# A change to a kernel

A Trainium2 kernel in raw Bass. Each change is traced through the code before it is run; then its result is given, and at the end why.

## The inputs

From the reference program:

~~~python
kernel_name = 'mk_gnn_preln_d2_gnn_r8_4a5d30'
~~~

The reference program's inputs, by name, type and shape:

~~~text
x: float32 [6250, 256]
src: int32 [106250]
dst: int32 [106250]
edge_attr_4: float32 [106250, 4]
edge_attr_8: float32 [106250, 8]
node_vec1: float32 [6250, 1]
L0_gnn_W_sc0: float32 [64, 64]
L0_gnn_W_sc1: float32 [64, 64]
L0_gnn_W_lin1_0: float32 [64, 64]
L0_gnn_W_lin1_1: float32 [64, 64]
L0_gnn_fc_w0: float32 [8, 64]
L0_gnn_fc_w1: float32 [64, 256]
L0_gnn_W_lin2_0: float32 [128, 64]
L0_gnn_W_lin2_1: float32 [128, 64]
L1_gnn_W0: float32 [256, 256]
L1_gnn_al0: float32 [4, 64]
L1_gnn_ar0: float32 [4, 64]
L1_gnn_b0: float32 [256]
L1_gnn_W1: float32 [256, 256]
L1_gnn_al1: float32 [4, 64]
L1_gnn_ar1: float32 [4, 64]
L1_gnn_b1: float32 [256]
~~~

## The kernel

This version passes the check below. Parts that the changes do not touch are left out, as marked.

~~~python
from contextlib import ExitStack
import concourse.bass as bass
from concourse import mybir
F32 = mybir.dt.float32
I32 = mybir.dt.int32
ACT = mybir.ActivationFunctionType
ALU = mybir.AluOpType
AX = mybir.AxisListType
P = 128
N = 6250
E = 106250
D = 256
MUL = 64
HEADS = 4
HF = D // HEADS
NBAS = 8
RN = 64
# ... lines 18 to 22 left out
NW = 128
# ... lines 24 to 50 left out
def allocate(nc, ctx, io):
# ... lines 52 to 54 left out
    def sb(name, shape, dt=F32):
        return ctx.enter_context(nc.sbuf_tensor(name, shape, dt))
# ... lines 57 to 67 left out
    m.nodes = sb("nodes", [P, 5 * NC])
# ... lines 69 to 112 left out
def setup_stage(nc, m):
    io = m.io
    with ExitStack() as ctx:
        def sb(name, shape, dt=F32):
            return ctx.enter_context(nc.sbuf_tensor(name, shape, dt))
        def sem(name):
            return m.sems.enter_context(nc.semaphore(name))
# ... lines 120 to 176 left out
        def _(sp):
# ... lines 178 to 190 left out
            for c in range(2):
                for half in range(2):
                    rows = slice(half * MUL, half * MUL + MUL)
                    at = half * MUL
                    scalar_part = c == 0 and half == 0
                    todo.append((m.lin1[rows, c, at:at + MUL], io["W_lin1_0" if scalar_part else "W_lin1_1"]))
                    todo.append((m.lin1[rows, c, 2 * MUL + at:2 * MUL + at + MUL],
# ... lines 198 to 267 left out
        def _(dve):
# ... lines 269 to 299 left out
            marks["rows"] = count[0]
# ... lines 301 to 336 left out
            marks["table"] = count[0]
# ... lines 338 to 352 left out
            assert (marks["first"], marks["rows"], marks["table"], marks["flags"]) == (
# ... lines 354 to 411 left out
def node_buffers(m):
# ... lines 413 to 423 left out
    b.rows = part(2 * ZW)
# ... lines 425 to 448 left out
def input_stage(nc, m):
    V = nc.vector
    with ExitStack() as ctx:
        def sem(name):
            return m.sems.enter_context(nc.semaphore("in_" + name))
        def ps(name, cols):
            return ctx.enter_context(nc.psum_tensor("in_" + name, [P, cols], F32))
# ... lines 456 to 459 left out
        s_go, s_bn, s_mv, s_sd, s_rs, s_nm, s_h, s_pT, s_hT, s_pO, s_rows, s_skip = [
            sem(n) for n in ("go", "bn", "mv", "sd", "rs", "nm", "h", "pT", "hT", "pO", "rows", "skip")]
# ... lines 462 to 466 left out
        def _(sp):
# ... lines 468 to 473 left out
            def store(n, r):
                u = r % 2
                sp.wait_ge(s_rows, n + 1)
                sp.dma_start(rows_of(m.h_rows, n), tile(b.rows[u])).then_inc(st_rows[u], 16)
# ... lines 478 to 512 left out
        def _(act):
# ... lines 514 to 526 left out
            def copy_hT(n, r):
                act.wait_ge(s_pT, n + 1)
                wait_slot(act, s_pO, n, 2)
                nc.scalar.copy(b.hT[r % 2], pT[r % 2][:]).then_inc(s_hT, 1)
            def rows(n, r):
                u = r % 2
                act.wait_ge(s_skip, n + 1)
                act.wait_ge(st_rows[u], slot_stored(n, u))
                for t in range(2):
                    zs = m.nvec[:, bass.ds(n * 2 + (NT + t), 1)]
                    ins = nc.scalar.activation(tile(b.rows[u])[:, t, :], pO[u][t][:, 0:D], ACT.Copy, scale=zs)
                ins.then_inc(s_rows, 1)
            in_order(act, (0, hidden), (-1, sd), (1, copy_hT), (2, rows))
        @block.tensor
        def _(pe):
# ... lines 542 to 550 left out
            def products(n, r):
                u = r % 2
                pe.wait_ge(s_hT, n + 1)
                wait_slot(pe, s_rows, n, 2)
                for t in range(2):
                    for c in range(2):
                        out = pO[u][t][:, :].rearrange("p (k f) -> p k f", k=2)[:, :, c * P:(c + 1) * P]
                        ins = nc.tensor.matmul(out, b.hT[u][:, c * PB + t * P:c * PB + (t + 1) * P],
                                               m.lin1[:, c, :], start=(c == 0), stop=True, skip_group_check=True)
                ins.then_inc(s_pO, 1)
            in_order(pe, (0, transposes), (1, products))
# ... lines 562 to 567 left out
STAGED = G + NB + 1
def stage_sources(nc, act, m, v, idx, idx_ready):
    g = load_group(act, m, v)
    nc.scalar.copy(idx, m.src[:, bass.ds(g * G, G)]).then_inc(idx_ready, 1)
    return g
def stage_places(nc, act, m, v, g, staged, columns, staged_ready):
    first = load_columns(act, m, v)
    minus_base = m.minus_base[:, bass.ds(v, 1)]
    nc.scalar.activation(staged[:, 0:G], m.dst[:, bass.ds(g * G, G)], ACT.Identity, bias=minus_base)
    nc.scalar.activation(staged[:, G:STAGED], m.first[:, bass.ds(g, 1), :].rearrange("p o k -> p (o k)"), ACT.Relu,
                         bias=minus_base)
    nc.scalar.copy(columns, m.pick_cols[:, bass.ds(first, NW)]).then_inc(staged_ready, 1)
def relative_places(V, rel, staged):
    places = staged[:, 0:G].rearrange("p (j t) -> p j t", j=NB)
    beyond = staged[:, G:G + NB].rearrange("p (j o) -> p j o", o=1).broadcast_to([P, NB, 2])
# ... lines 583 to 587 left out
def picked_nodes(V, pick, columns, staged):
    return V.tensor_scalar(pick, columns, staged[:, G + NB:STAGED], None, ALU.is_equal)
def conv_stage(nc, m):
    V = nc.vector
    UNIT = 4
    BLOCKS = 8
    with ExitStack() as ctx:
        def sem(name):
            return m.sems.enter_context(nc.semaphore("ce_" + name))
        free, free_nodes = [0], [4 * NC]
        def part(width, parts=P, slots=2):
            a = [m.scratch[0:parts, free[0] + u * width:free[0] + (u + 1) * width] for u in range(slots)]
            free[0] += slots * width
            assert free[0] <= SCRATCH
            return a
        def nodes_part(width, slots):
            a = [m.nodes[:, free_nodes[0] + u * width:free_nodes[0] + (u + 1) * width] for u in range(slots)]
            free_nodes[0] += slots * width
            assert free_nodes[0] <= 5 * NC
            return a
        xg = part(UNIT * D, slots=4)
        hots = part(G * 4 * TW)
        hidT = part(GE // 2)
        ea8 = part(GE // 2, 2 * NBAS, 1)[0]
        msg = nodes_part(UNIT * BLOCKS * MUL, 2)
        pick = nodes_part(NW, 2)
        sums = nodes_part(BLOCKS * MUL, 1)[0]
        hot = nodes_part(G * TW, 1)[0]
        columns = part(NW, slots=4)
        harmonics = part(4 * G, slots=4)
        staged = part(STAGED, slots=4)
        rel = part(G, slots=1)[0]
        idx = [a.bitcast(I32) for a in part(G, slots=4)]
        node = Mem()
        node.y = nodes_part(4 * PB, 1)[0]
        node.h = node.y[:, 0:2 * D]
        node.x = nodes_part(2 * D, 1)[0]
        node.hT = part(2 * PB, slots=1)[0]
        node.rows = part(2 * ZW, slots=1)[0]
        node.zero = part(1, slots=1)[0]
        node.stat, node.mv, node.sd, node.rs, node.nm = [part(w, slots=1)[0] for w in (12, 4, 2, 2, 2)]
        ps_w = [ctx.enter_context(nc.psum_tensor(f"ce_w{q}", [P, UNIT, 4, MUL], F32)) for q in range(2)]
        ps_hid = ctx.enter_context(nc.psum_tensor("ce_hid", [P, GE // 2], F32))
        ps_part = ctx.enter_context(nc.psum_tensor("ce_part", [P, BLOCKS * MUL], F32))
        ps_sum = ctx.enter_context(nc.psum_tensor("ce_sum", [P, 4, NW], F32))
        ps_node = ctx.enter_context(nc.psum_tensor("ce_node", [P, 512], F32))
        ea8_in = sem("ea8_in")
        x_in, y_in, s_pX, s_x1, s_bn, s_mv, s_sd, s_rs, s_nm, s_h, s_pT, s_hT, s_pZ, s_rows, st_x1, st_hT, st_rows, dve_go = [
            sem("node_" + n) for n in ("x_in", "y", "pX", "x1", "bn", "mv", "sd", "rs", "nm", "h", "pT", "hT", "pZ", "rows",
                                       "st_x1", "st_hT", "st_rows", "dve_go")]
        node_cols = chunks(m.nodes[:, 0:4 * NC], 4)
        got = [sem(f"gathered{u}") for u in range(4)]
        (sp_done, idx_ready, staged_ready, harmonics_ready, pool_go, hid_ps, hid_ready, w_ready, msg_ready, rel_ready, hot_ready,
         hots_ready, pick_ready, unit_summed, sums_ready, summed, added) = [
            sem(n) for n in ("sp_done", "idx_ready", "staged_ready", "harmonics_ready", "pool_go", "hid_ps", "hid_ready", "w_ready",
                             "msg_ready", "rel_ready", "hot_ready", "hots_ready", "pick_ready", "unit_summed",
                             "sums_ready", "summed", "added")]
        block = ctx.enter_context(nc.Block())
        @block.sync
        def _(sp):
            last_quad = load_last_quad(sp, m)
            def load(v):
                g = load_group(sp, m, v)
                sp.dma_start(ea8, m.io["ea8_t"][bass.ds(g * 2 * NBAS, 2 * NBAS), :]).then_inc(ea8_in, 16)
            def load_x(n, k):
                sp.wait_ge(s_h, k + 1)
                sp.wait_ge(st_x1, k * 16 + 16)
                sp.dma_start(tile(node.x), rows_of(m.x_skip, n)).then_inc(x_in, 16)
            def store_x1(n, k):
                sp.wait_ge(s_x1, k + 1)
                sp.dma_start(rows_of(m.x1_rows, n), tile(node.x)).then_inc(st_x1, 16)
            def store_hT(n, k):
                sp.wait_ge(s_hT, k + 1)
                sp.dma_start(m.hT[0][bass.ds(n, 1), :, :].rearrange("o p n -> (o p) n"), node.hT).then_inc(st_hT, 16)
            def store_rows(n, k):
                sp.wait_ge(s_rows, k * 2 + 4)
                sp.dma_start(rows_of(m.z_rows[0], n), tile(node.rows, ZW)).then_inc(st_rows, 16)
            slot = Mem()
            def step(quad, r, ahead):
                v = quad * 4 + r
                if r == 0:
                    slot.n = load_block(sp, m, quad)
                    load_x(slot.n, quad)
                if ahead >= 2:
                    sp.wait_ge(hid_ps, v + 2)
# ... lines 673 to 681 stand in the diff
                sp.sem_inc(st, 16)
            load(0)
            sp.wait_ge(hid_ps, 1)
            load(1)
            all_steps(sp, last_quad, step)
            first, lead = load_rest(sp, m, last_quad)
            with sp.Fori(first, REAL) as n:
                for part_of in (load_x, store_x1, store_hT, store_rows):
                    part_of(n, n + lead)
            sp.wait_ge(ea8_in, last_quad * 64 + 64).then_inc(sp_done, 1)
            for st in (st_x1, st_hT, st_rows):
                sp.wait_ge(st, (lead + REAL) * 16 + 16).then_inc(sp_done, 1)
        @block.scalar
        def _(act):
            last_quad = load_last_quad(act, m)
            def stage(v, r):
                g = stage_sources(nc, act, m, v, idx[r], idx_ready)
                stage_places(nc, act, m, v, g, staged[r], columns[r], staged_ready)
                nc.scalar.copy(harmonics[r], m.sh[:, bass.ds(g * (4 * G), 4 * G)]).then_inc(harmonics_ready, 1)
            def silu(v, u):
                act.wait_ge(hid_ps, v + 1)
                nc.scalar.activation(hidT[u], ps_hid[:, :], ACT.Silu, scale=NBAS ** -0.5).then_inc(hid_ready, 1)
            def deviation_of(k):
                act.wait_ge(s_mv, k + 1)
                var = node.mv.rearrange("p (t k) -> p t k", k=2)[:, :, 1]
                nc.scalar.activation(node.sd, var, ACT.Sqrt, bias=m.eps[:, 0:1]).then_inc(s_sd, 1)
            def hidden_state(k):
                act.wait_ge(s_nm, k + 1)
                for t in range(2):
                    ins = nc.scalar.activation(tile(node.h)[:, t, :], tile(node.x)[:, t, :], ACT.Relu,
                                               bias=node.nm[:, t:t + 1], scale=node.rs[:, t:t + 1])
                ins.then_inc(s_h, 1)
            def copy_hT(k):
                act.wait_ge(s_pT, k + 2)
                act.wait_ge(st_hT, k * 16 + 16)
                nc.scalar.copy(node.hT, ps_node[:, :]).then_inc(s_hT, 1)
            def rows(k, t):
                act.wait_ge(s_pZ, k * 2 + (t + 1))
                if t == 0:
                    act.wait_ge(st_rows, k * 16 + 16)
# ... lines 722 to 743 stand in the diff
            all_steps(act, last_quad, step)
            first, lead = load_rest(act, m, last_quad)
            with act.Fori(first, REAL) as n:
                k = n + lead
                deviation_of(k)
                hidden_state(k)
                copy_hT(k)
                rows(k, 0)
                rows(k, 1)
        @block.gpsimd
        def _(pool):
            last_quad = load_last_quad(pool, m)
            def step(quad, r, ahead):
                v = quad * 4 + r
                pool.wait_ge(idx_ready, v + 1).then_inc(pool_go, 1)
                for q in range(2):
                    u = (2 * r + q) % 4
                    pool.wait_ge(msg_ready, v * 2 + (q + 1)).then_inc(pool_go, 1)
                    for i in range(UNIT):
                        k = 2 * i + q
                        nc.gpsimd.indirect_dma_start(
                            xg[u][:, i * D:(i + 1) * D], None, m.h_rows,
                            bass.IndirectOffsetOnAxis(ap=idx[r][:, k:k + 1], axis=0)).then_inc(got[u], 16)
            all_steps(pool, last_quad, step)
        @block.tensor
        def _(pe):
            last_quad = load_last_quad(pe, m)
            def hidden(v):
                pe.wait_ge(ea8_in, v * 16 + 16)
                nc.tensor.matmul(ps_hid[:, :], m.fc0[:, :], ea8, start=True, stop=True).then_inc(hid_ps, 1)
            def weights(v, u, q):
                if q == 0:
                    pe.wait_ge(hid_ready, v + 1)
                pe.wait_ge(msg_ready, v * 2 + (q - 1 + UNIT))
                for a in range(2):
                    for half in range(2):
                        rows = slice(half * RN, half * RN + RN)
                        col = (2 * a + q) * P
                        ins = nc.tensor.matmul(ps_w[q][:, 2 * half + a, :, :].rearrange("p k f -> p (k f)"),
                                               hidT[u][rows, col:col + P], m.fc1[rows, :], start=True, stop=True)
                ins.then_inc(w_ready, 1)
            def tile_sums(v, u, q):
                pe.wait_ge(msg_ready, v * 2 + (q + 1 + UNIT))
                if q == 0:
                    pe.wait_ge(hots_ready, v + 1)
                    pe.wait_ge(sums_ready, v + 1)
                for c in range(4):
                    for j in range(NB):
                        k = 2 * j + q
                        blocks = msg[q][:, j * BLOCKS * MUL:(j + 1) * BLOCKS * MUL].rearrange("p (b f) -> p b f", b=BLOCKS)
                        out = ps_part[j * TW:(j + 1) * TW, :].rearrange("p (b f) -> p b f", b=BLOCKS)
                        at = (k * 4 + c) * TW
                        if c == 0:
                            here, these = out[:, 1:BLOCKS:2, :], blocks[:, 0:4, :]
                        else:
                            here, these = out[:, 0:2 * c + 1:2 * c, :], blocks[:, 3 + c:8:4 - c, :]
                        ins = nc.tensor.matmul(here, hots[u][:, at:at + TW], these,
                                               start=(q == 0 and c == 0), stop=(q == 1), skip_group_check=True)
                ins.then_inc(unit_summed, 1)
            def window_sums(v, u):
                pe.wait_ge(sums_ready, v + 2)
                pe.wait_ge(pick_ready, v + 1)
                pe.wait_ge(added, v + 2)
                for c in range(4):
                    ins = nc.tensor.matmul(ps_sum[:, c, :], sums[:, c * P:(c + 1) * P], pick[u],
                                           start=(c == 0), stop=True, skip_group_check=True)
                ins.then_inc(summed, 1)
            def outputs(k):
                y = chunks(node.y, 4)
                pe.wait_ge(y_in, k + 1)
                pe.wait_ge(s_rows, k * 2 + 2)
                for t in range(2):
                    out = ps_node[:, t * D:(t + 1) * D].rearrange("p (b f) -> p b f", b=4)
                    for c in range(4):
                        ins = nc.tensor.matmul(out[:, c, :], y[:, c, t * P:(t + 1) * P], m.lin2[:, min(c, 1), :],
                                               start=(t == 0 and c == 0), stop=True, skip_group_check=True)
                ins.then_inc(s_pX, 1)
            def transposes(k):
                h = tile(node.h)
                pe.wait_ge(s_h, k + 2)
                for c in range(2):
                    for t in range(2):
                        ins = nc.tensor.transpose(ps_node[:, c * PB + t * P:c * PB + (t + 1) * P],
                                                  h[:, t, c * P:(c + 1) * P], m.ident[:])
                ins.then_inc(s_pT, 1)
            def table(k, t):
                pe.wait_ge(s_hT, k + 1)
                if t == 1:
                    pe.wait_ge(s_rows, k * 2 + 3)
                for c in range(2):
                    ins = nc.tensor.matmul(ps_node[:, 0:ZW], node.hT[:, c * PB + t * P:c * PB + (t + 1) * P],
                                           m.wz[0][:, c, :], start=(c == 0), stop=(c == 1))
                ins.then_inc(s_pZ, 1)
            def step(quad, r, ahead):
                v = quad * 4 + r
                u = r % 2
                tile_sums(v, u, 0)
# ... lines 841 to 858 stand in the diff
            pe.sem_inc(s_rows, 2)
            hidden(0)
            weights(0, 0, 0)
            weights(0, 0, 1)
            all_steps(pe, last_quad, step)
            first, lead = load_rest(pe, m, last_quad)
            with pe.Fori(first, REAL) as n:
                k = n + lead
                outputs(k)
                transposes(k)
                table(k, 0)
                table(k, 1)
        @block.vector
        def _(dve):
            last_quad = load_last_quad(dve, m)
            def products(v, r, q, gathered):
                u = (2 * r + q) % 4
                x = xg[u].rearrange("p (i b f) -> p i b f", i=UNIT, b=4)
                out = msg[q].rearrange("p (i b f) -> p i b f", i=UNIT, b=BLOCKS)
                w = ps_w[q]
                dve.wait_ge(unit_summed, v * 2 + (q + 1))
                dve.wait_ge(w_ready, v * 2 + (q + 1))
                dve.wait_ge(got[u], gathered)
                V.tensor_tensor(out[:, :, 0:8:7, :], w[:, :, 0:2, :], x[:, :, 0:1, :].broadcast_to([P, UNIT, 2, MUL]), ALU.mult)
                for k in range(2):
                    ins = V.tensor_tensor(out[:, :, 1 + 3 * k:4 + 3 * k, :], w[:, :, 2 + k:3 + k, :].broadcast_to([P, UNIT, 3, MUL]),
                                          x[:, :, 1:4, :], ALU.mult)
                ins.then_inc(msg_ready, 1)
# ... lines 887 to 895 stand in the diff
                V.tensor_tensor(hots[r % 2].rearrange("p (k c n) -> p k c n", k=G, c=4),
                                hot.rearrange("p (k o n) -> p k o n", k=G, o=1).broadcast_to([P, G, 4, TW]),
                                harmonics[r].rearrange("p (k c o) -> p k c o", k=G, o=1).broadcast_to([P, G, 4, TW]),
                                ALU.mult).then_inc(hots_ready, 1)
            def add_window(v):
                base = load_base(dve, m, v)
                dve.wait_ge(summed, v + 2)
                dve.wait_ge(added, v + 2)
                cols = m.nodes[:, 0:4 * NC].rearrange("p (c n) -> p c n", c=4)[:, :, bass.ds(base, NW)]
                V.tensor_tensor(cols, cols, ps_sum[:, :, :], ALU.add).then_inc(added, 1)
            def fixed(n, k, windows):
                dve.wait_ge(s_pT, k + 1)
                dve.wait_ge(added, windows).then_inc(dve_go, 1)
                at = node_cols[:, :, bass.ds(n * PB, PB)]
                V.tensor_copy(chunks(node.y, 4), at).then_inc(y_in, 1)
                dve.wait_ge(y_in, k + 1).then_inc(dve_go, 1)
                V.tensor_copy(at[:, 0:3, :], node.zero.rearrange("p (c o) -> p c o", c=1).broadcast_to([P, 3, PB]))
            def state(n, k):
                x = tile(node.x)
                dve.wait_ge(x_in, k * 16 + 16)
                dve.wait_ge(s_pX, k + 1)
                for t in range(2):
                    zc = m.nvec[:, bass.ds(n * 2 + t, 1)]
                    V.scalar_tensor_tensor(x[:, t, 0:MUL], ps_node[:, t * D:t * D + MUL], zc, x[:, t, 0:MUL],
                                           ALU.mult, ALU.add)
                    ins = V.scalar_tensor_tensor(
                        x[:, t, MUL:D].rearrange("p (v c) -> p v c", c=3),
                        ps_node[:, t * D + MUL:(t + 1) * D].rearrange("p (c v) -> p v c", c=3), zc,
                        x[:, t, MUL:D].rearrange("p (v c) -> p v c", c=3), ALU.mult, ALU.add)
                ins.then_inc(s_x1, 1)
                dve.wait_ge(s_x1, k + 1)
                for t in range(2):
                    ins = V.bn_stats(node.stat[:, 6 * t:6 * t + 6], x[:, t, :])
                ins.then_inc(s_bn, 1)
                dve.wait_ge(s_bn, k + 1).then_inc(dve_go, 1)
                for t in range(2):
                    ins = V.bn_aggr(node.mv[:, 2 * t:2 * t + 2], node.stat[:, 6 * t:6 * t + 6])
                ins.then_inc(s_mv, 1)
            def scales(k):
                dve.wait_ge(s_sd, k + 1)
                V.reciprocal(node.rs, node.sd).then_inc(s_rs, 1)
                dve.wait_ge(s_rs, k + 1)
                mean = node.mv.rearrange("p (t k) -> p t k", k=2)[:, :, 0]
                V.scalar_tensor_tensor(node.nm, mean, -1.0, node.rs, ALU.mult, ALU.mult).then_inc(s_nm, 1)
            slot = Mem()
            def step(quad, r, ahead):
                v = quad * 4 + r
# ... lines 943 to 959 stand in the diff
            dve.sem_inc(s_pT, 1)
# ... lines 961 to 966 stand in the diff
            first, lead = load_rest(dve, m, last_quad)
            with dve.Fori(first, REAL) as n:
                k = n + lead
                fixed(n, k, last_quad * 4 + 6)
                state(n, k)
                scales(k)
def gat_stage(nc, m, layer):
    V = nc.vector
    with ExitStack() as ctx:
        def sem(name):
            return m.sems.enter_context(nc.semaphore(f"ge{layer}_" + name))
        def sb(name, shape, dt=F32):
            return ctx.enter_context(nc.sbuf_tensor(f"ge{layer}_" + name, shape, dt))
        def ps(name, shape):
            return ctx.enter_context(nc.psum_tensor(f"ge{layer}_" + name, shape, F32))
        free, free_scratch = [3 * NC], [0]
        def part(width, parts=P):
            a = m.nodes[0:parts, free[0]:free[0] + width]
            free[0] += width
            assert free[0] <= 5 * NC
            return a
        def scratch(width, parts=P):
            a = m.scratch[0:parts, free_scratch[0]:free_scratch[0] + width]
            free_scratch[0] += width
            assert free_scratch[0] <= SCRATCH
            return a
        zg = [part(G * ZW) for r in range(4)]
        hot = [scratch(G * TW) for r in range(4)]
        hots = scratch(G * HEADS * TW)
        hotT = scratch(2 * P)
        selT = scratch(NB * TW)
        pick = [scratch(NW) for u in range(2)]
        columns = [scratch(NW) for r in range(4)]
        staged = [scratch(STAGED) for r in range(4)]
        rel = scratch(G)
        idx = [scratch(G).bitcast(I32) for r in range(4)]
        erw = [scratch(HEADS) for r in range(4)]
        er4 = scratch(NB * HEADS)
        sums = scratch(D + HEADS)
        seg = [scratch(P + 1, LANES) for u in range(2)]
        run = [scratch(2 * LANES, 1) for u in range(2)]
        state = scratch(2 * LANES, 1)
        ends = scratch(2 * P, LANES)
        start_at = scratch(1, LANES)
        top = scratch(P, LANES)
        raw = scratch(TR)
        score = [scratch(LANES) for u in range(2)]
        diff = [scratch(LANES) for u in range(2)]
        ex = [scratch(LANES) for u in range(2)]
        node = Mem()
        node.x, node.h, node.hT, node.skip = [part(2 * PB) for _ in range(4)]
        node.rows = part(2 * ZW)
        node.den = part(PB, HEADS)
        node.zero = part(1)
        fd = [sb(f"fd{u}", [LANES, 1]) for u in range(2)]
        fac = [sb(f"fac{u}", [LANES, 1]) for u in range(2)]
        ps_eT = ps("eT", [LANES, 512])
        ps_hotT = ps("hotT", [P, 512])
        ps_er = ps("er", [P, 512])
        ps_node = ps("node", [P, 512])
        ps_runs = ps("runs", [P, 512])
        ps_part = ps("part", [P, 512])
        ps_sum = [ps(f"sum{u}", [P, 512]) for u in range(2)]
        FAC = 3 * NW
        eT = ps_eT[:, 0:P]
        lv = ps_runs[0:1, 0:2 * LANES]
        ini = ps_runs[0:LANES, 128:130]
        ps_max = ps_runs[:, 256:256 + LANES]
        ps_er4 = ps_hotT[:, 2 * P:2 * P + HEADS]
        (x_in, skip_in, s_max, s_den, s_pR, s_t, s_v, s_neg, s_ex, s_em, s_hT, s_pT, s_pZ, s_rows, st_hT, st_rows) = [
            sem("node_" + n) for n in ("x_in", "skip_in", "max", "den", "pR", "t", "v", "neg", "ex", "em", "hT", "pT", "pZ",
                                       "rows", "st_hT", "st_rows")]
        ROWS = 2 if layer == 0 else 1
        er_in = [sem(f"er_in{r}") for r in range(4)]
        seg_in = [sem(f"seg_in{u}") for u in range(2)]
        got = [sem(f"gathered{r}") for r in range(4)]
        (sp_done, pe_go, idx_ready, staged_ready, pool_go, rel_ready, hot_ready, pick_ready, hotT_ps, hotT_ready, er4_ps, er4_ready,
         er_ready, raw_ready, score_ready, eT_ready, ends_ready, lv_ready, state_ready, ini_ready, init_ready, fwd_ready,
         max_ready, maxT_ready, diff_ready, ex_ready, hots_ready, hots_act_ready, half_summed, part_summed, sums_ready, scaled,
         summed, added) = [
            sem(n) for n in ("sp_done", "pe_go", "idx_ready", "staged_ready", "pool_go", "rel_ready", "hot_ready", "pick_ready",
# ... lines 1048 to 1050 left out
                             "half_summed", "part_summed", "sums_ready", "scaled", "summed", "added")]
# ... lines 1052 to 1061 left out
        def _(sp):
# ... lines 1063 to 1079 left out
            def store_rows(n, k):
                sp.wait_ge(s_rows, k * ROWS + 2 * ROWS)
                if layer == 0:
                    sp.dma_start(rows_of(m.z_rows[1], n), tile(node.rows, ZW)).then_inc(st_rows, 16)
                else:
                    sp.dma_start(rows_of(m.io["out"], n), tile(node.rows)).then_inc(st_rows, 16)
# ... lines 1086 to 1090 left out
            def step(quad, r, ahead):
# ... lines 1092 to 1097 left out
                if ahead >= 4:
                    sp.wait_ge(er4_ps, v + 1)
                    load_er(v + 4, r)
                if ahead >= 2:
# ... lines 1102 to 1123 left out
        def _(act):
            last_quad = load_last_quad(act, m)
            def copy_hotT(v):
                act.wait_ge(hotT_ps, v + 1)
                nc.scalar.copy(hotT, ps_hotT[:, 0:2 * P]).then_inc(hotT_ready, 1)
# ... lines 1129 to 1135 left out
            def rows(k, t):
                act.wait_ge(s_pZ, k * 2 + (t + 1))
                if t == 0:
                    act.wait_ge(st_rows, k * 16 + 16)
                nc.scalar.copy(node.rows[:, t * ZW:(t + 1) * ZW], ps_node[:, 0:ZW]).then_inc(s_rows, 1)
            groups = [stage_sources(nc, act, m, r, idx[r], idx_ready) for r in range(4)]
            for r in range(4):
                stage_places(nc, act, m, r, groups[r], staged[r], columns[r], staged_ready)
            for v in range(2):
                copy_hotT(v)
            def step(quad, r, ahead):
# ... lines 1147 to 1151 left out
                if ahead >= 2:
                    copy_hotT(v + 2)
                if ahead >= 4:
# ... lines 1155 to 1164 left out
                nc.scalar.copy(sums, ps_part[:, 0:D + HEADS]).then_inc(sums_ready, 1)
                if r == 1:
                    exponential(quad)
                if r >= 2 and layer == 0:
                    rows(quad, r - 2)
                if ahead >= 4:
                    act.wait_ge(pick_ready, v + 1)
                    stage_places(nc, act, m, v + 4, group, staged[r], columns[r], staged_ready)
            all_steps(act, last_quad, step)
            first, lead = load_rest(act, m, last_quad)
            with act.Fori(first, REAL) as n:
                k = n + lead
                exponential(k)
                if layer == 0:
                    rows(k, 0)
                    rows(k, 1)
        @block.gpsimd
        def _(pool):
            last_quad = load_last_quad(pool, m)
            def step(quad, r, ahead):
# ... lines 1185 to 1195 left out
        def _(pe):
# ... lines 1197 to 1241 left out
            def tile_sums(v, r, q):
                pe.wait_ge(hots_ready, v * 2 + (q + 1))
                if q == 0:
                    pe.wait_ge(sums_ready, v + 1)
                else:
                    pe.wait_ge(hots_act_ready, v + 1)
                for h in range(HEADS):
                    for j in range(NB):
                        k = 2 * j + q
                        ins = nc.tensor.matmul(ps_part[j * TW:(j + 1) * TW, h * HF:(h + 1) * HF], weighted(k, h),
                                               zg[r][:, k * ZW + h * HF:k * ZW + (h + 1) * HF],
                                               start=(q == 0 and h == 0), stop=(q == 1), skip_group_check=True)
                for j in range(NB):
                    k = 2 * j + q
                    ins = nc.tensor.matmul(ps_part[j * TW:(j + 1) * TW, D:D + HEADS], one_hot(r, k),
                                           lanes(ex[r % 2])[:, k, :], start=False, stop=(q == 1), skip_group_check=True)
                return ins
            def window_sums(v, u):
                pe.wait_ge(sums_ready, v + 2)
                pe.wait_ge(pick_ready, v + 1)
                for c in range(2):
                    nc.tensor.matmul(ps_sum[u][:, c * NW:(c + 1) * NW], sums[:, c * P:(c + 1) * P], pick[u],
                                     start=False, stop=True, skip_group_check=True)
                nc.tensor.matmul(ps_sum[u][0:HEADS, 2 * NW:3 * NW], sums[:, D:D + HEADS], pick[u],
# ... lines 1266 to 1273 left out
            def table(k, t):
                pe.wait_ge(s_hT, k + 2)
                if t == 1:
                    pe.wait_ge(s_rows, k * 2 + 3)
                for c in range(2):
                    ins = nc.tensor.matmul(ps_node[:, 0:ZW], node.hT[:, c * PB + t * P:c * PB + (t + 1) * P],
                                           m.wz[1][:, c, :], start=(c == 0), stop=(c == 1))
                ins.then_inc(s_pZ, 1)
# ... lines 1282 to 1288 left out
            pe.sem_inc(sums_ready, 1)
# ... lines 1290 to 1304 left out
            def step(quad, r, ahead):
                v = quad * 4 + r
                u = r % 2
                if ahead >= 1:
                    line_up(v + 1)
                tile_sums(v, r, 0).then_inc(half_summed, 1)
                if ahead >= 1:
                    hand_back(v + 1)
                if ahead >= 2:
                    spread_er(v + 2)
                if ahead >= 3:
                    block_er(v + 3, (r + 3) % 4, quad * 16 + (16 if r == 0 else 32))
                tile_sums(v, r, 1).then_inc(part_summed, 1)
                if ahead >= 1:
# ... lines 1319 to 1321 left out
                if r >= 2 and layer == 0:
                    table(quad, r - 2)
                if r == 2 and layer == 1:
                    to_rows(quad)
                if ahead >= 3:
                    transpose_hot(v + 3, (r + 3) % 4)
                if ahead >= 2:
# ... lines 1329 to 1333 left out
            with pe.Fori(first, REAL) as n:
                k = n + lead
                spread(k)
                if layer == 0:
                    table(k, 0)
                    table(k, 1)
# ... lines 1340 to 1342 left out
        def _(dve):
# ... lines 1344 to 1346 left out
            def one_hots(v, r):
                dve.wait_ge(staged_ready, v + 1)
                relative_places(V, rel.rearrange("p (q j) -> p j q", j=NB), staged[r]).then_inc(rel_ready, 1)
                V.tensor_tensor(selT.rearrange("p (j n) -> p j n", j=NB),
                                m.drop[:, :].rearrange("p (o n) -> p o n", o=1).broadcast_to([P, NB, TW]),
                                staged[r][:, G:G + NB].rearrange("p (j o) -> p j o", o=1).broadcast_to([P, NB, TW]),
                                ALU.is_equal)
                dve.wait_ge(rel_ready, v + 1)
                one_hots_of(V, m, hot[r], rel).then_inc(hot_ready, 1)
            def node_picks(v, r):
                picked_nodes(V, pick[r % 2], columns[r], staged[r]).then_inc(pick_ready, 1)
# ... lines 1358 to 1363 left out
            def scores(v, r, gathered):
                dve.wait_ge(er_ready, v + 1)
                dve.wait_ge(got[r], gathered)
# ... lines 1367 to 1446 left out
            def output(k):
# ... lines 1448 to 1450 left out
                V.tensor_tensor(node.rows[:, 0:2 * D], ps_node[:, :], node.skip, ALU.add).then_inc(s_rows, 1)
# ... lines 1452 to 1459 left out
            one_hots(0, 0)
            place_er(0)
            one_hots(1, 1)
# ... lines 1463 to 1469 left out
            one_hots(2, 2)
# ... lines 1471 to 1474 left out
            def step(quad, r, ahead):
# ... lines 1476 to 1486 left out
                if ahead >= 1:
# ... lines 1488 to 1497 left out
                if ahead >= 3:
                    one_hots(v + 3, (r + 3) % 4)
                node_picks(v, r)
                if ahead >= 1:
                    into_tiles(v + 1, 1 - u)
                if ahead >= 3:
                    place_er(v + 3)
                if ahead >= 1:
                    finish_tiles(v + 1, 1 - u)
                if ahead >= 2:
# ... lines 1508 to 1510 left out
                if ahead >= 1:
                    differences(v + 1, 1 - u)
                if ahead >= 2:
# ... lines 1514 to 1541 left out
def kernel(**inputs):
# ... lines 1543 to 1546 left out
    def padded(rows, n, fill=0):
        out = np.full((n,) + rows.shape[1:], fill, rows.dtype)
        out[:rows.shape[0]] = rows
# ... lines 1550 to 1577 left out
~~~

## The check

Each version is built for the chip and then run in the instruction-level simulator with its race detector on. The run must end, and the outputs must be finite and agree with the reference within bounds. A version can fail by a data race, a semaphore race, a deadlock, NaN or inf, wrong values, a read of memory that it has not written, or a refusal by the build. The simulator fills memory that was never written with NaN and refuses most reads of bytes that still belong to an earlier tile.

## Change 1, to the kernel above

~~~diff
--- before.py
+++ after.py
@@ -673,9 +673,8 @@
                     load(v + 2)
                 if r == 1:
                     store_x1(slot.n, quad)
-                if r == 2:
+                if r == 3:
                     store_hT(slot.n, quad)
-                if r == 3:
                     store_rows(slot.n, quad)
             sp.sem_inc(s_h, 1)
             for st in (st_x1, st_hT, st_rows):
@@ -722,22 +721,22 @@
                 nc.scalar.copy(node.rows[:, t * ZW:(t + 1) * ZW], ps_node[:, 0:ZW]).then_inc(s_rows, 1)
             def step(quad, r, ahead):
                 v = quad * 4 + r
+                if ahead >= 1:
+                    silu(v + 1, (r + 1) % 2)
+                if r == 2:
+                    deviation_of(quad)
+                if r == 3:
+                    copy_hT(quad)
+                act.wait_ge(unit_summed, v * 2 + 4)
+                nc.scalar.copy(sums, ps_part[:, :]).then_inc(sums_ready, 1)
                 if r == 2:
                     hidden_state(quad)
-                if ahead >= 1:
-                    silu(v + 1, (r + 1) % 2)
-                act.wait_ge(unit_summed, v * 2 + 4)
-                nc.scalar.copy(sums, ps_part[:, :]).then_inc(sums_ready, 1)
-                if r == 1:
-                    deviation_of(quad)
-                if r == 2:
-                    copy_hT(quad)
+                if r == 3:
+                    rows(quad, 0)
+                if ahead >= 4:
+                    stage(v + 4, r)
                 if r == 3:
                     rows(quad, 1)
-                if ahead >= 4:
-                    stage(v + 4, r)
-                if r == 2:
-                    rows(quad, 0)
             for r in range(4):
                 stage(r, r)
             silu(0, 0)
@@ -841,18 +840,18 @@
                 if ahead >= 1:
                     hidden(v + 1)
                     weights(v + 1, 1 - u, 0)
-                if r == 2:
+                if r == 3:
                     transposes(quad)
-                if r == 3:
-                    table(quad, 1)
                 tile_sums(v, u, 1)
                 if ahead >= 1:
                     weights(v + 1, 1 - u, 1)
+                if r == 3:
+                    table(quad, 0)
                 window_sums(v, u)
                 if r == 0:
                     outputs(quad)
-                if r == 2:
-                    table(quad, 0)
+                if r == 3:
+                    table(quad, 1)
             pe.sem_inc(summed, 1)
             pe.sem_inc(sums_ready, 1)
             pe.sem_inc(unit_summed, 2)
@@ -887,9 +886,10 @@
             def one_hots(v, r):
                 dve.wait_ge(staged_ready, v + 1)
                 relative_places(V, rel.rearrange("p (j t) -> p j t", j=NB), staged[r]).then_inc(rel_ready, 1)
-                picked_nodes(V, pick[r % 2], columns[r], staged[r]).then_inc(pick_ready, 1)
                 dve.wait_ge(rel_ready, v + 1)
                 one_hots_of(V, m, hot, rel).then_inc(hot_ready, 1)
+            def node_picks(v, r):
+                picked_nodes(V, pick[r % 2], columns[r], staged[r]).then_inc(pick_ready, 1)
             def scaled_one_hots(v, r):
                 dve.wait_ge(hot_ready, v + 1)
                 dve.wait_ge(harmonics_ready, v + 1)
@@ -943,17 +943,19 @@
                 gathered = quad * 128 + (r // 2 + 1) * 64
                 if r == 0:
                     slot.n = load_block(dve, m, quad)
+                products(v, r, 0, gathered)
+                if ahead >= 1:
+                    one_hots(v + 1, (r + 1) % 4)
                 if r == 2:
                     scales(quad)
-                products(v, r, 0, gathered)
+                products(v, r, 1, gathered)
                 add_window(v - 1)
+                if ahead >= 1:
+                    node_picks(v + 1, (r + 1) % 4)
                 if r == 0:
                     fixed(slot.n, quad, quad * 4 + 2)
                 if r == 1:
                     state(slot.n, quad)
-                if ahead >= 1:
-                    one_hots(v + 1, (r + 1) % 4)
-                products(v, r, 1, gathered)
                 if ahead >= 1:
                     scaled_one_hots(v + 1, (r + 1) % 4)
             V.memset(node.zero, 0.0)
@@ -961,6 +963,7 @@
             dve.sem_inc(msg_ready, UNIT)
             V.memset(ps_sum[:], 0.0).then_inc(added, 1)
             one_hots(0, 0)
+            node_picks(0, 0)
             scaled_one_hots(0, 0)
             all_steps(dve, last_quad, step)
             add_window(last_quad * 4 + 3)
~~~

### Trace

1. The diff, hunk by hunk.
 - SP step: `store_hT` moves from r==2 to r==3, ahead of `store_rows`. Touches node.hT, `s_hT`, `st_hT`.
 - ACT step: `silu` goes first; `deviation_of` moves from r=1 to r=2 before the copy of `sums`; `copy_hT` moves to r=3 before that copy; `hidden_state` moves after it at r=2; `rows(0)` moves to r=3 before `stage`, and `rows(1)` after it.
 - PE step: `transposes` moves to r=3 in the middle; `table(0)` and `table(1)` sit at r=3 on either side of `window_sums`. Bank: ps_node.
 - DVE `one_hots` loses the pick; new `node_picks` holds it.
 - DVE step: `one_hots` follows products q=0, then `scales` at r=2, products q=1, `add_window`, `node_picks`, `fixed`/`state`, `scaled_one_hots`.
 - DVE prologue: `node_picks(0, 0)` added.

2. Node chain in one quad k, in the new order. r=0: DVE `fixed` waits `s_pT >= k+1` (one preset by `dve.sem_inc(s_pT, 1)`), increments `y_in`; PE `outputs` at the end of r=0 waits `y_in >= k+1` and `s_rows >= 2k+2` (preset 2). r=1: `state` waits `s_pX >= k+1` and x_in, then yields s_x1, s_bn, s_mv. r=2: ACT `deviation_of` waits `s_mv >= k+1`, yields s_sd; DVE `scales` waits `s_sd`, yields s_nm; ACT `hidden_state` waits `s_nm`. r=3: PE `transposes` waits `s_h >= k+2` (one preset), ACT `copy_hT` waits `s_pT >= k+2`, PE `table(0)` waits `s_hT >= k+1`, ACT `rows(0)` waits s_pZ >= 2k+1, PE `table(1)` waits `s_rows >= 2k+3`, ACT `rows(1)` waits s_pZ >= 2k+2. Each source stands at an earlier or the same r.

3. Does r=2 deadlock between ACT and DVE? DVE at r=2: products(v,0), one_hots(v+1), scales. Products(v,0) waits `unit_summed >= 2v+1`, with preset 2 that is PE's tile_sums(v-1,1) counting 2v+2, so 2v+1 is tile_sums(v-1,0); and `w_ready >= 2v+1`, from weights(v,0) in PE step v-1. one_hots waits `staged_ready >= v+2`. ACT stages four ahead: v+1 was staged at step v-3, or in the prologue. ACT at r=2: silu(v+1) waits `hid_ps >= v+2`, from hidden(v+1) in PE step v after tile_sums(v,0). That needs `msg_ready >= 2v+5`, less preset 4 = 2v+1, i.e. products(v,0), already issued before `scales`. It also needs `hots_ready >= v+1`, from scaled_one_hots(v) in DVE step v-1, and `sums_ready >= v+1` with preset 1, i.e. ACT's sums of v-1. All precede. Then deviation_of needs s_mv from DVE step r=1. Closed: no cycle up to `scales`.

4. Then ACT waits `unit_summed >= 2v+4`, i.e. tile_sums(v,1) done. That needs products(v,1) on DVE, after `scales`, which needs only `s_sd`. Products(v,1) needs w_ready 2v+2 = weights(v,1), in PE step v-1. PE in step v: weights(v+1,0) waits `hid_ready >= v+2` (silu(v+1), first in ACT) and `msg_ready >= 2(v+1)+3 = 2v+5`, products(v,0), already met. Good. tile_sums(v,1) waits 2v+6: products(v,1). weights(v+1,1) waits 2v+2+4=2v+6. Good.

5. r=3 on PE: `transposes` before tile_sums(v,1) waits hidden_state, which ACT issues at r=2 after its sums copy; that copy needs only PE tile_sums of r=2. ACT r=3: silu needs hidden(v+1), before transposes on PE. copy_hT needs transposes and `st_hT >= 16k+16`, with preset 16 the store of quad k-1. PE then tile_sums(v,1): needs DVE products(v,1). DVE at r=3: products(v,0), one_hots, products(v,1), no node wait. `table(0)` waits s_hT from copy_hT, before ACT's sums wait: fine. `window_sums(v)` waits `sums_ready >= v+2` (ACT's copy of v), `pick_ready >= v+1`, `added >= v+2`. ACT's copy precedes rows(0): fine. `table(1)` waits rows(0); then rows(1). ACT's stage(v+4) stands between, waiting on nothing printed.

6. `added >= v+2`: memset gives 1, add_window(v-1) in DVE step v gives more. Does add_window run for v-1 = -1? It waits `summed >= v+1` and `added >= v+1` for argument v-1; `pe.sem_inc(summed, 1)` presets 1. At v=0: summed>=1, added>=1, adds zeros; added becomes 2. window_sums(0) waits added >= 2. At v, add_window(v-1) waits summed v+1, i.e. window_sums(v-1), in PE step v-1 before the outputs. Now add_window stands after products(v,1), so ACT and PE do not need it earlier: PE's window_sums(v) comes after tile_sums(v,1). Fine. At r=0 in the next quad PE window_sums(v-1) precedes table(1), so the waits of table(1) do not hold add_window.

7. `fixed(quad k)` waits `added >= 4k+2`: at v=4k, after add_window(v-1), added = 1+(4k+1)=4k+2. Met. `s_pT >= k+1`: transposes of quad k-1, which previously ran at r=2 and now at r=3 of quad k-1; PE gets there before. It guards node.y aliasing node.h (`node.h = node.y[:, 0:2 * D]`): transposes read h. Closed for the overlay.

8. ps_node: outputs(k) at r=0 writes after `s_rows >= 2k+2`, rows of quad k-1 (2(k-1)+2, plus preset 2 = 2k+2). So rows(1) of k-1 has read. Does this close a loop? PE r=0 end waits ACT rows(1) at the end of the previous step, which needs table(1) and comes before ACT's step v. Fine. transposes overwrites ps_node after state read it: s_h depends on s_nm, s_rs, s_sd, s_mv, s_x1, so state is done. table(0) overwrites after copy_hT by `s_hT`. table(1) after rows(0) by `s_rows >= 2k+3`. Rows(0) reads after s_pZ 2k+1. PSUM bank conflicts closed.

9. node.hT: table(1) of k reads it; copy_hT(k+1) writes it. Ordered through s_pZ and ACT's rows(1) wait. SP's read of hT is guarded by st_hT. node.rows: rows(0) waits st_rows 16k+16. SP store_rows waits `s_rows >= 2k+4` at r=3, both rows in. SP order at r=3: store_hT then store_rows; SP then goes to the next quad's load_x, which waits `s_h >= k+2` for k+1, and st_x1. SP at r=3 first waits hid_ps v+2 and loads v+2 ahead of the stores, so hidden(v+2) is not starved. Next, at r=0 load(v+2) follows load_x, both satisfied.

10. SP delayed by store_rows at r=3: load for step v+3 happens at the next SP step, after rows(1) of r=3. PE hidden(v+2) in step v+1 has its ea8 loaded already. No loop.

11. node.x: store_x1 at SP r=1 reads; hidden_state reads; load_x(k+1) waits s_h and st_x1. s_x1 is awaited in order. hidden_state itself waits s_nm, where x is complete. node.h is written by ACT into node.y at r=2: outputs(k) must have read y; s_nm descends from state's wait on s_pX. fixed's y writes (tensor_copy) are complete by y_in. Closed.

12. Split picks. pick[(v+1)%2] is read by window_sums(v-1), and node_picks(v+1) overwrites it. Formerly one_hots(v+1) ran after add_window(v-1), whose `summed >= v+1` wait covers window_sums(v-1). Now node_picks(v+1) stands after add_window(v-1), so the wait still covers it. The early one_hots writes rel and hot. rel: read by one_hots_of(v) on DVE; hot is read by scaled_one_hots(v). Is there a wait on completion of scaled_one_hots(v) before hot is rewritten by one_hots(v+1)? Reader and writer are both DVE. The write after read on the same engine was there before with products and adds between; now products(v,0) stands between, three large instructions. Does an intermediate wait prove hots_ready(v)? products(v,0) waits `unit_summed >= 2v+1`: tile_sums(v-1,0), not v. Earlier the same gap was bridged by nothing stronger until products.

13. Was that so? Earlier: scaled_one_hots(v) at the end of step v-1; in step v products(v,0), add_window(v-1) waiting summed v+1, which needs window_sums(v-1), sums of v-1, nothing of hots(v). So the old order carried no semaphore either for hot; the prologue with one_hots(0), scaled, products is alike. The rel pair: one_hots_of(v) completes by the hot_ready wait in scaled_one_hots(v). Closed.

14. hots[(v+1)%2]: written by scaled_one_hots(v+1), read by tile_sums(v-1,·). products(v,1) waits `unit_summed >= 2v+2`, which with preset 2 is tile_sums(v-1,1). It precedes still. Closed.

15. staged[r] and columns[r]: stage(v+4) on ACT rewrites slot r after DVE's one_hots(v) and node_picks(v) read it. What orders it? ACT waits `unit_summed >= 2v+4`, i.e. tile_sums(v,1), behind tile_sums(v,0) on PE, which waits hots_ready v+1 from scaled_one_hots(v), issued after node_picks(v) on DVE; moreover `msg_ready` of products(v,·), issued later still. Does completion of scaled_one_hots(v) imply node_picks(v) complete? DVE queue is strict FIFO with drain between. Old code had the pick before one_hots_of, whose hot_ready wait was an added link; the pick's own pick_ready was never awaited by DVE there either. Same for harmonics[r]: scaled_one_hots(v) by hots_ready. idx[r]: pool reads for v; products(v,1) waits got, then msg_ready. Closed.

16. ACT's `sums` write: sums(v) while window_sums(v-1) reads? Before: the ACT wait unit_summed 2v+4, tile_sums(v,1), later on PE than window_sums(v-1). PE matmuls complete in program order; unchanged. With table(1) and transposes further between, still ordered.

17. PSUM of ps_w: weights(v+1,0) writes ps_w[0] after msg_ready 2v+5, products(v,0). ps_sum: add_window(v-1) reads, window_sums(v) waits added v+2. ps_hid: hidden(v+1) overwrites after silu(v); weights(v,0)'s `hid_ready >= v+1` precedes on PE. hidT[u]: silu(v+1) writes the slot last read by weights(v-1,1); it waits hid_ps v+2, which PE issues after that. Closed.

18. msg: products(v,0) overwrites msg[0] after unit_summed 2v+1 = tile_sums(v-1,0). Gathers: xg slots by msg_ready; preset 4 offsets `v*2+q+1`, unchanged.

19. Semaphore `dve_go` and the Fori tail keep their text. In the tail, rows, hT and s_h continue the counts; at the start k = lead+first and all quad work is issued. Tail ACT: deviation_of after rows(1) of the last quad; fixed waits `added >= 4*last_quad+6`, from add_window(last): 1 + (4*last_quad+5) = that. When ahead is 0 at the last step, silu, one_hots and stage drop out; `transposes` and both tables remain. SP stores at r=3 remain. Good.

20. DVE data hazards. `scales`: reciprocal waits s_sd; mv was read through s_mv→s_sd. nm and rs next rewritten only after hidden_state(k): next-quad scales waits s_sd(k+1), ACT later than hidden_state(k). node.sd rewrite by deviation_of(k+1): ACT proceeds after s_nm(k). mv rewrite by state(k+1): scales(k) done via x_in, itself after s_h. Closed. Node columns: fixed waits added with `dve_go`; zeros land before add_window(v) in the next step, with products and waits between, as far as printed. The zero write is not awaited by semaphore, but the next add reads m.nodes outside this block or after intervening DVE instructions: products(v,1) formerly stood directly after `fixed`; now scaled_one_hots and products(v+1,0) and (1) stand between, more than before.

21. Weighing. No cycle appears; each moved reader has its wait. The riskiest new access is one_hots(v+1) rewriting `hot` soon after scaled_one_hots(v) reads it. Next is node_picks(v+1) into pick, closed by `dve.wait_ge(summed, v + 2)` in the preceding add_window(v-1). Forecast: it passes.

Verdict before the run: it passes the check (chance of passing: 84 in 100).

### Result

The version passed the check. It also gave the right result on a Trainium2 chip.

## Why change 1 passed

A near version failed with a data race:

~~~text
RaceCondition: Single-core race (core 0)
READ(nodes) without proper synchronization with prior op WRITE(nodes) which is DVE instruction #394, but this READ is only synchronized with DVE instructions through #386.
Prior Instruction I-3581 : DVE TensorScalarPtr out=[dt.float32@nodes_set+30720:[[33280, 128], [1, 128]]] in=[dt.float32@scratch_set+7936:[[9476, 128], [1, 128]], dt.float32@scratch_set+8358:[[9476, 128], [1, 1]]] op0=AluOpType.is_equal reverse0=False op1=AluOpType.bypass reverse1=False apply_transpose=False is_tensor_scalar_addr=False is_scalar_tensor_tensor=False is_tensor_tensor_scan=False negate_second_output=False  update:S[ce_pick_ready]++1
[cut]
~~~

From that version to this one:

~~~diff
--- before.py
+++ after.py
@@ -887,7 +887,8 @@
                 dve.wait_ge(staged_ready, v + 1)
                 relative_places(V, rel.rearrange("p (j t) -> p j t", j=NB), staged[r]).then_inc(rel_ready, 1)
-                picked_nodes(V, pick[r % 2], columns[r], staged[r]).then_inc(pick_ready, 1)
                 dve.wait_ge(rel_ready, v + 1)
                 one_hots_of(V, m, hot, rel).then_inc(hot_ready, 1)
+            def node_picks(v, r):
+                picked_nodes(V, pick[r % 2], columns[r], staged[r]).then_inc(pick_ready, 1)
             def scaled_one_hots(v, r):
                 dve.wait_ge(hot_ready, v + 1)
@@ -950,4 +951,6 @@
                 products(v, r, 1, gathered)
                 add_window(v - 1)
+                if ahead >= 1:
+                    node_picks(v + 1, (r + 1) % 4)
                 if r == 0:
                     fixed(slot.n, quad, quad * 4 + 2)
@@ -961,4 +964,5 @@
             V.memset(ps_sum[:], 0.0).then_inc(added, 1)
             one_hots(0, 0)
+            node_picks(0, 0)
             scaled_one_hots(0, 0)
             all_steps(dve, last_quad, step)
~~~

`pick` has two slots, and `node_picks(v + 1, (r + 1) % 4)` rewrites the slot that `window_sums(v - 1)` reads. The passing version issues that write after `add_window(v - 1)`, whose `dve.wait_ge(summed, v + 2)` asks for `summed >= v+1` with this argument. With the preset of 1 from `pe.sem_inc(summed, 1)`, that count comes from `window_sums(v - 1)`, so PE has finished reading.

In the near version `picked_nodes` was still inside `one_hots`. That now runs after `products(v, r, 0, gathered)` and before `add_window(v - 1)`. The message names the `is_equal` write that updates `ce_pick_ready` as DVE #394, and a read synchronized only through #386. The read's instruction is cut; it is likely a matmul of `window_sums(v - 1)`, whose wait on the pick is only `pick_ready >= v`, while this write raises the count to v+2. The lines that differ move just this write behind the wait. `node_picks(0, 0)` keeps the first increment of `pick_ready`.

Before the change the pick was also in `one_hots`, but that call stood after `add_window(v - 1)`, so the same wait protected it. The rule, that a slot's rewrite must follow a wait that proves its last reader on another engine is done, comes from the code's semaphores and the message.

The trace in hindsight. The deciding step is 12, which puts `node_picks(v+1)` behind `summed >= v+1`.

Step 13 is false in "the old order carried no semaphore either for hot", as is step 12's "bridged by nothing stronger": `one_hots(v+1)` waits `rel_ready >= v+2` before writing `hot`, and that increment is from `relative_places`, queued on DVE behind `scaled_one_hots(v)`.

Step 20 is false in "products(v,1) formerly stood directly after `fixed`": `one_hots(v+1)` stood between. Its "more than before" is false too: both orders have `scaled_one_hots`, two `products` and one `one_hots` before the next add, and the new `one_hots` lacks the pick, so one instruction fewer. So is "The zero write is not awaited by semaphore": before `add_window(v)`, `one_hots(v+2)` waits `rel_ready >= v+3`, an increment queued on DVE behind that write.

Step 20 leaned on what was printed, and step 5 on the left-out `load_group`. The pass settles that no deadlock arises.

To carry over. When a write into a two-slot buffer is moved earlier on its engine, find the wait that proves the slot's last reader on another engine is done and keep the write behind it, splitting the helper if only one of its writes needs that wait.
